# A change to a kernel

A Trainium2 kernel in raw Bass. Each change is traced through the code before it is run; then its result is given, and at the end why.

## The inputs

From the reference program:

~~~python
kernel_name = 'mk_gnn_resnorm_d1_gnn_r64_a9a081'
_drawn_inputs = setup_inputs
def setup_inputs(seed: int=0):
    np.random.seed(seed)
    _w = jnp.asarray
    def _rec_inputs():
        import jax
        import jax.numpy as jnp
        _gk = jax.random.key(seed)
        x = -0.000202 + 1 * jax.random.normal(jax.random.fold_in(_gk, 1), (100000, 64), jnp.float32)
        src = jax.random.randint(jax.random.fold_in(_gk, 2), (50000,), 0, 100000, jnp.int32)
        dst = jax.random.randint(jax.random.fold_in(_gk, 3), (50000,), 0, 100000, jnp.int32)
        _o = jnp.argsort(dst, stable=True)
        src = src[_o]
        dst = dst[_o]
        edge_attr_32 = -8.62073e-06 + 0.999901 * jax.random.normal(jax.random.fold_in(_gk, 12), (50000, 32), jnp.float32)
        return (x, src, dst, edge_attr_32)
    x, src, dst, edge_attr_32 = _rec_inputs()
    def _L0_gnn_setup():
        import jax, jax.numpy as jnp
        import numpy as np
        IN_DIM, E_DIM, OUT_DIM = (64, 32, 64)
        N_NODES, N_EDGES = (100000, 15625)
        NEG_SLOPE = 0.2
        key = jax.random.key(seed)
        ks = jax.random.split(key, 9)
        gain = float(np.sqrt(2.0))
        def xavier(k, shape):
            fan_out, fan_in = shape
            std = gain * np.sqrt(2.0 / (fan_in + fan_out))
            return jax.random.normal(k, shape, dtype=jnp.float32) * std
        nfeats = jax.random.normal(ks[0], (N_NODES, IN_DIM), dtype=jnp.float32)
        efeats = jax.random.normal(ks[1], (N_EDGES, E_DIM), dtype=jnp.float32)
        src = jax.random.randint(ks[2], (N_EDGES,), 0, N_NODES, dtype=jnp.int32)
        dst = jax.random.randint(ks[3], (N_EDGES,), 0, N_NODES, dtype=jnp.int32)
        proj_w = xavier(ks[4], (OUT_DIM, IN_DIM + E_DIM))
        attn_w = xavier(ks[5], (1, 2 * IN_DIM))
        attn_b = jnp.zeros((1,), dtype=jnp.float32)
        apply_w = xavier(ks[6], (OUT_DIM, IN_DIM + OUT_DIM))
        apply_b = jnp.zeros((OUT_DIM,), dtype=jnp.float32)
        return {'nfeats': nfeats, 'efeats': efeats, 'src': src, 'dst': dst, 'proj_w': proj_w, 'attn_w': attn_w, 'attn_b': attn_b, 'apply_w': apply_w, 'apply_b': apply_b}
    _L0_gnn_all = _L0_gnn_setup()
    _L0_gnn_in = {k: v for k, v in _L0_gnn_all.items() if k in ('proj_w', 'attn_w', 'attn_b', 'apply_w', 'apply_b')}
    del _L0_gnn_all
    return {'x': x, 'src': src, 'dst': dst, 'edge_attr_32': edge_attr_32, 'L0_gnn_proj_w': _L0_gnn_in['proj_w'], 'L0_gnn_attn_w': _L0_gnn_in['attn_w'], 'L0_gnn_attn_b': _L0_gnn_in['attn_b'], 'L0_gnn_apply_w': _L0_gnn_in['apply_w'], 'L0_gnn_apply_b': _L0_gnn_in['apply_b']}
def setup_inputs(seed=0):
    import zlib
    import numpy as np
    out = dict(_drawn_inputs(seed))
    spreads = {'L0_gnn_apply_b': (0.0, 0.1)}
    factors = {}
    for name, (base, spread) in spreads.items():
        noise = np.random.default_rng([zlib.crc32(name.encode()), seed]).standard_normal(out[name].shape)
        drawn = base * np.exp(spread * noise) if base else spread * noise
        out[name] = jnp.asarray(drawn.astype(out[name].dtype))
    for name, factor in factors.items():
        out[name] = (out[name] * factor).astype(out[name].dtype)
    return out
~~~

## The kernel

This version passes the check below. Parts that the changes do not touch are left out, as marked.

~~~python
import concourse.bass as bass
from concourse import mybir
from contextlib import ExitStack
FP32, BF16, I32 = mybir.dt.float32, mybir.dt.bfloat16, mybir.dt.int32
ALU, ACT, AX = mybir.AluOpType, mybir.ActivationFunctionType, mybir.AxisListType
# ... lines 6 to 12 stand in the diff
LAST_NODES = N_NODES - (NW - 1) * NPB
RING = 12
NSB = -(-NQ // 4)
WC = -(-NSB * 16 // 80) * 16
# ... lines 17 to 22 stand in the diff
def gnn_kernel(nc, x, src, dst, ef, proj_w, attn_w, attn_b, apply_w, apply_b, out):
    ef_scratch = nc.dram_tensor("ef_scratch", (NWP, P * FE), FP32, kind="Internal").ap()
# ... lines 25 to 30 stand in the diff
            return ctx.enter_context(nc.sbuf_tensor(name, shape, dt))
        def sem(name):
            return ctx.enter_context(nc.semaphore(name))
        bank = [ctx.enter_context(nc.psum_tensor(f"bank{i}", [P, 512], FP32)) for i in range(8)]
        iota_i = sb("iota_i", [P, NWP], I32)
        ident = sb("ident", [P, P])
        order_i = sb("order_i", [P, PW], I32)
        order = sb("order", [P, PW])
        node_i = sb("node_i", [P, 2], I32)
        node_id = sb("node_id", [P, 2])
        base_i = sb("base_i", [P, 5], I32)
        base = sb("base", [P, 5])
# ... lines 43 to 48 stand in the diff
        eps_col = sb("eps_col", [P, 1])
        proj_sb = sb("proj_sb", [F, FV])
        a1_twice = sb("a1_twice", [F, 2 * F])
        a2_sb = sb("a2_sb", [F, F])
        a2_t = sb("a2_t", [F, F])
        edge_w = sb("edge_w", [FV, P])
        node_w = sb("node_w", [P, 2 * F])
        attn_dst = sb("attn_dst", [P, PW])
        attn_b_col = sb("attn_b_col", [P, 1])
# ... lines 58 to 63 left out
        bias3 = sb("bias3", [3, 8 * F], BF16)
# ... lines 65 to 67 left out
        parity = sb("parity", [P, NWP, 2])
        src_col = sb("src_col", [P, NWP], I32)
        links = sb("links", [16, NSB, 3, P + 1], BF16)
        same = links[:, :, 0, :]
        apart = links[:, :, 1, :]
# ... lines 73 to 78 stand in the diff
        last_node = sb("last_node", [P, 1])
        block_key = sb("block_key", [P, 1])
        chunk_begin = sb("chunk_begin", [P, 1])
        chunk_edge = sb("chunk_edge", [P, 1])
# ... lines 83 to 123 left out
        def sb_early(name, shape, dt=FP32):
            return early.enter_context(nc.sbuf_tensor(name, shape, dt))
# ... lines 126 to 137 left out
        win_src_i = sb_early("win_src_i", [WC, 5, P], I32)
        win_src = sb_early("win_src", [WC, 5, P])
        win_dst = win_src
        local = sb_early("local", [WC, 5, P])
        local16 = sb_early("local16", [WC, 5, P], BF16)
# ... lines 143 to 151 stand in the diff
        span_i = sb("span_i", [P, NW], I32)
        rest = sb("rest", [P, NW])
        n_chunks = sb("n_chunks", [P, NW])
        ones_row = sb("ones_row", [P, NW])
        chunks_to = sb("chunks_to", [P, NW])
# ... lines 157 to 181 left out
        scale = sb("scale", [PW, 2])
# ... lines 183 to 197 left out
        vt_ps = bank[0][0:FV, :].rearrange("p (w e) -> p w e", w=4)
        xt_ps = bank[1][:, 0:4 * PW].rearrange("p (w n) -> p w n", w=4)
        y_ps = bank[2][:, 0:4 * (F + 1)].rearrange("p (w f) -> p w f", w=4)
# ... lines 201 to 206 stand in the diff
        s_iota = sem("s_iota")
        s_weights = [sem(f"s_weights{i}") for i in range(11)]
        s_ds = sem("s_ds")
# ... lines 210 to 233 left out
        s_gath = [sem(f"s_gath{i}") for i in range(RING)]
        s_ef = [sem(f"s_ef{i}") for i in range(RING)]
        s_x = [sem(f"s_x{i}") for i in range(RING)]
        s_loc = [sem(f"s_loc{i}") for i in range(4)]
        s_tr = sem("s_tr")
        s_cp = sem("s_cp")
        s_ys = sem("s_ys")
        s_ycp = sem("s_ycp")
        s_hot_t = sem("s_hot_t")
        s_parts = sem("s_parts")
# ... lines 244 to 256 left out
        s_stat = sem("s_stat")
        s_var = sem("s_var")
        s_ln = sem("s_ln")
# ... lines 260 to 265 stand in the diff
        s_fix = sem("s_fix")
        s_where = sem("s_where")
        s_c_src = sem("s_c_src")
# ... lines 269 to 301 left out
        def all_stored(eng):
            for slot in range(3):
                n = len(range(slot, NQ, 3))
                extra = NW - 4 * (NQ - 1) - 1 if (NQ - 1) % 3 == slot else 0
                eng.wait_ge(s_store[slot], 16 * (n + extra + 1))
# ... lines 307 to 323 left out
        def _(sp):
            for slot in range(3):
                sp.sem_inc(s_store[slot], 16)
            sp.sem_inc(s_norm, 4)
            sp.dma_start(dst_rows_i[:], dst.rearrange("(q e) -> q e", e=RE)).then_inc(s_weights[0], 16)
            sp.wait_ge(s_pad, 1)
            sp.dma_start(prev_i[1:RQ, :], dst[0:(RQ - 1) * RE].rearrange("(q e) -> q e", e=RE)[:, RE - 1:RE],
                         allow_slow_non_contiguous=True).then_inc(s_weights[1], 16)
# ... lines 332 to 335 left out
            sp.dma_start(edge_w[0:F, F:F + 1], attn_w[:, 0:F].rearrange("o f -> f o"),
                         allow_slow_non_contiguous=True).then_inc(s_weights[7], 16)
            sp.dma_start(attn_dst[0:F, 0:1], attn_w[:, F:2 * F].rearrange("o f -> f o"),
                         allow_slow_non_contiguous=True).then_inc(s_weights[8], 16)
            sp.dma_start(attn_dst[F:P, 1:2], attn_w[:, F:2 * F].rearrange("o f -> f o"),
                         allow_slow_non_contiguous=True).then_inc(s_weights[8], 16)
            sp.dma_start(attn_b_col[:], attn_b.unsqueeze(0).to_broadcast([P, 1])).then_inc(s_weights[9], 16)
            sp.dma_start(bias_f[:], apply_b.unsqueeze(0).to_broadcast([3, F])).then_inc(s_weights[10], 16)
            sp.wait_ge(s_starts, 1)
            sp.dma_start(first_scratch.rearrange("(c p) -> p c", c=5), first_edge[:],
                         allow_slow_non_contiguous=True).then_inc(s_first_out, 16)
            def edge_features(c):
                sp.wait_ge(s_wef, 16 * (c + 1))
                sp.dma_start(ef_scratch[c * WC:(c + 1) * WC, :], win_ef[:]).then_inc(s_wef_out, 16)
# ... lines 350 to 360 left out
            sp.dma_start(first_row[:], first_scratch.unsqueeze(0).to_broadcast([P, NWP])).then_inc(s_first_row, 16)
            def load(q, j):
# ... lines 363 to 366 left out
                if isinstance(q, int) and q == NQ - 1:
                    for w in range(NW - 4 * (NQ - 1)):
                        g = 4 * q + w
                        n_here = min(NPB, N_NODES - g * NPB)
                        sp.dma_start(x_sb[0:n_here // 2, j, w, :],
                                     x[g * NPB:g * NPB + n_here, :].rearrange("(p j) f -> p (j f)", j=2)
                                     ).then_inc(s_x[j], 16)
                else:
                    sp.dma_start(x_sb[:, j, :, :],
                                 x[bass.ds(q * (4 * NPB), 4 * NPB), :].rearrange("(w p j) f -> p w (j f)", w=4, j=2)
                                 ).then_inc(s_x[j], 16)
# ... lines 378 to 381 left out
                sp.dma_start(pair_b[:, j % 4, :],
                             pair_scratch[bass.ds(q * 4, 4), :].rearrange("w e -> (w e)").unsqueeze(0)
                             .to_broadcast([PW, 4 * P])).then_inc(s_loc[j % 4], 16)
            def step(q, j, i):
                if isinstance(q, int) and q in (4, 6, 8, 10):
# ... lines 387 to 392 stand in the diff
                    slot = (j - 13) % 3
                    sp.wait_ge(s_norm, m + 5)
                    if isinstance(m, int) and m == NQ - 1:
                        for w in range(NW - 4 * (NQ - 1)):
                            g = 4 * m + w
                            n_here = min(NPB, N_NODES - g * NPB)
                            sp.dma_start(out[g * NPB:g * NPB + n_here, :].rearrange("(p j) f -> p (j f)", j=2),
                                         out_sb[0:n_here // 2, slot, 2 * w:2 * w + 2, :]
                                         .rearrange("p c f -> p (c f)")).then_inc(s_store[slot], 16)
                    else:
                        sp.dma_start(out[bass.ds(m * (4 * NPB), 4 * NPB), :]
                                     .rearrange("(w p j) f -> p w (j f)", w=4, j=2),
                                     out_sb[:, slot, :, :].rearrange("p (w j) f -> p w (j f)", w=4)
                                     ).then_inc(s_store[slot], 16)
            load(0, 0)
            quads(sp, step, NQ - 1 + 13)
            all_stored(sp)
        @block.gpsimd
        def _(pool):
            nc.gpsimd.iota(iota_i[:, 0:P], pattern=[[1, P]], base=0, channel_multiplier=-1).then_inc(s_iota, 1)
# ... lines 413 to 418 stand in the diff
            pool.wait_ge(s_starts, 1)
            def edge_features(c):
                ge(pool, s_wef_out, 16 * c)
                pool.indirect_dma_start(out=win_ef[:], out_offset=None,
                                        in_=ef.rearrange("a b -> (a b)").unsqueeze(0),
                                        in_offset=bass.IndirectOffsetOnAxis(ap=start_ef[:, c:c + 1], axis=1)
                                        ).then_inc(s_wef, 16)
            edge_features(0)
            for c in range(5):
                pool.indirect_dma_start(out=win_src_i[:, c, :], out_offset=None, in_=src.unsqueeze(0),
                                        in_offset=bass.IndirectOffsetOnAxis(ap=start_i[:, c:c + 1], axis=1)
                                        ).then_inc(s_wsrc, 16)
            for c in range(5):
                pool.indirect_dma_start(out=win_dst_i[:, c, :], out_offset=None, in_=dst.unsqueeze(0),
                                        in_offset=bass.IndirectOffsetOnAxis(ap=start_i[:, c:c + 1], axis=1)
                                        ).then_inc(s_wdst, 16)
            def step(q, j, i):
# ... lines 436 to 441 left out
                ge(pool, s_tr, q - RING + 1)
                part(pool)
                for w in range(4):
                    pool.indirect_dma_start(out=v_sb[:, j, w, 0:F], out_offset=None, in_=x,
                                            in_offset=bass.IndirectOffsetOnAxis(
# ... lines 447 to 452 stand in the diff
                edge = pool.value_load(chunk_i[0:1, 0:1], min_val=0, max_val=N_EDGES - P)
                node = pool.value_load(chunk_i[0:1, 1:2], min_val=0, max_val=N_NODES - NPB)
                pool.dma_start(c_src[:], src[bass.ds(edge, P)].unsqueeze(1),
                               allow_slow_non_contiguous=True).then_inc(s_c_src, 16)
                pool.dma_start(c_x[:], x[bass.ds(node, NPB), :].rearrange("(p j) f -> p (j f)", j=2)
                               ).then_inc(s_c_x, 16)
                pool.dma_start(c_v[:, F:FV], ef[bass.ds(edge, P), :]).then_inc(s_c_ef, 16)
                pool.wait_ge(s_c_src, g * 16 + 16)
                part(pool)
                pool.indirect_dma_start(out=c_v[:, 0:F], out_offset=None, in_=x,
                                        in_offset=bass.IndirectOffsetOnAxis(ap=c_src[:, 0:1], axis=0)
# ... lines 464 to 475 left out
        def _(act):
            nc.scalar.preload_act_table_set("natural_log_exp_and_others")
            def step(q, j, i):
                a, m = q - 1, q - 13
                if is_quad(a):
                    act.wait_ge(s_ys, a + 1)
                    nc.scalar.copy(y_sb[:, (j - 1) % RING, :, :], y_ps).then_inc(s_ycp, 1)
                if is_quad(q):
# ... lines 484 to 487 left out
                    nc.scalar.copy(xt_sb[:, j, :, :], xt_ps).then_inc(s_cp, 1)
                    if j % 6 == 5 and not (isinstance(q, int) and q + 7 >= NQ):
                        act.wait_ge(s_setup, 1)
                        nc.scalar.copy(src_now[:, j // 6, :], src_col[:, bass.ds((q + 7) * 4, 24)]).then_inc(s_src, 1)
                if is_pair_step(q, j):
                    t, at = i * 6 + (j - 12) // 2, (j - 12) % 4
                    act.wait_ge(s_var, t * 3 + 3)
                    nc.scalar.activation(ln_var[:, at:at + 2, :], var64[:, at:at + 2, :], ACT.Ln,
                                         bias=eps_col[0:PW, :], scale=1.0 / F).then_inc(s_ln, 1)
                if is_pair_step(q, j):
                    act.wait_ge(s_ln, t * 2 + 1)
                    nc.scalar.activation(rstd[:, at:at + 2, :], ln_var[:, at:at + 2, :], ACT.Exp,
                                         scale=-0.5).then_inc(s_ln, 1)
                if is_quad(m):
                    act.wait_ge(s_shift, i * 6 + (j - 13) // 2 + 1)
                    slot, n = slot_round(j, i, 13, 3)
                    act.wait_ge(s_store[slot], 16 * n)
                    for b in range(8):
                        last = nc.scalar.activation(out_sb[:, slot, b, :], r_sb[:, (j - 13) % 4, b, :], ACT.Identity,
                                                    bias=shift[:, (j - 13) % 4, b:b + 1],
                                                    scale=rstd[:, (j - 13) % 4, b:b + 1])
                    last.then_inc(s_norm, 1)
                if is_batch_step(q, j, 3):
                    k = i * 3 + (j - 6) // 4
# ... lines 512 to 517 stand in the diff
                nc.scalar.activation(scale[:], drop[:], ACT.Exp)
                for half in range(2):
                    last = nc.scalar.activation(c_exp[:, half, :], c_logit[:, half, :], ACT.Exp,
                                                bias=minus_max[:, half:half + 1])
                last.then_inc(s_c_exp, 1)
# ... lines 523 to 526 left out
                nc.scalar.activation(c_rstd[:], c_ln[:], ACT.Exp, scale=-0.5).then_inc(s_c_rstd, 1)
            repair(act, fix)
        @block.tensor
        def _(pe):
# ... lines 531 to 535 left out
            nc.tensor.transpose(bank[0][:, 64:128], a1_twice[:], ident[0:F, 0:F]).then_inc(s_wt, 1)
            pe.wait_ge(s_a2t, 1)
            pe.wait_ge(s_weights[3], 16)
            nc.tensor.matmul(bank[1][0:FV, 0:F], proj_sb[:], a2_t[:], start=True, stop=True).then_inc(s_ew, 1)
# ... lines 540 to 549 left out
            nc.tensor.transpose(bank[3][:, 0:WC], win_src[:, 4, :], ident[0:WC, 0:WC]).then_inc(s_src_t, 1)
# ... lines 551 to 553 left out
            nc.tensor.transpose(bank[2][:, 0:WC], local[:, 4, :], ident[0:WC, 0:WC]).then_inc(s_loc_t, 1)
            pe.wait_ge(s_setup, 1)
            def step(q, j, i):
                a, b, c = q - 1, q - 2, q - 9
                if is_quad(a):
                    pe.wait_ge(s_cp, a + 1)
# ... lines 560 to 565 left out
                    for w in range(4):
                        at = 256 * ((j - 1) % 2) + 2 * w
                        last = nc.tensor.matmul(bank[5][0:PW, at:at + PW],
                                                xt_sb[:, (j - 1) % RING, w, :], attn_dst[:], start=True, stop=True)
                    last.then_inc(s_ys, 1)
                if is_quad(b):
                    pe.wait_ge(s_parts, b * 4 + 4)
# ... lines 573 to 576 left out
                    for w in range(4):
                        last = nc.tensor.matmul(ds_ps[:, kd, 4 * ((j - 2) % 4) + w, :],
# ... lines 579 to 581 left out
                    last.then_inc(s_score, 1)
                if is_batch_step(q, j, 3):
# ... lines 584 to 586 left out
                    nc.tensor.transpose(row_ps, logit_l[:], ident[:]).then_inc(s_row, 1)
                if is_batch_step(q, j, 5):
# ... lines 589 to 591 left out
                    nc.tensor.transpose(weight_ps, weight[:], ident[0:16, 0:16])
                    nc.tensor.transpose(sum_ps, seg_sum[:], ident[0:16, 0:16]).then_inc(s_col, 1)
                if is_quad(q):
                    pe.wait_ge(s_gath[j], i * 64 + 64)
                    pe.wait_ge(s_ef[j], i * 16 + 16)
# ... lines 597 to 603 stand in the diff
                if is_quad(c):
                    h = h_ps[(j - 9) % 2]
                    ge(pe, s_r, c - 1)
                    nc.tensor.matmul(h[0:PW, :], ones3[:, 0:PW], bias3[:], start=True, stop=False)
                    for w in range(4):
                        at = w * 2 * F
                        nc.tensor.matmul(h[0:PW, at:at + 2 * F], xt_sb[:, (j - 9) % RING, w, :], node_w[:],
                                         start=False, stop=False)
                        if w == 0:
                            pe.wait_ge(s_hot, c + 1)
                        last = nc.tensor.matmul(h[0:PW, at:at + 2 * F], hot[:, (j - 9) % 2, w, :],
# ... lines 615 to 621 stand in the diff
            def fix(g):
                pe.wait_ge(s_c_x, g * 16 + 16)
                nc.tensor.transpose(bank[1][:, 0:PW], c_x[:], ident[0:PW, 0:PW])
                pe.wait_ge(s_c_gath, g * 16 + 16)
                pe.wait_ge(s_c_ef, g * 16 + 16)
                nc.tensor.transpose(bank[1][0:FV, P:2 * P], c_v[:], ident[:]).then_inc(s_c_tr, 1)
# ... lines 628 to 635 left out
                for half in range(2):
                    last = nc.tensor.transpose(bank[1][:, half * PW:(half + 1) * PW], c_weight[:, half, :],
                                               ident[0:PW, 0:PW])
                last.then_inc(s_c_wt, 1)
                pe.wait_ge(s_c_wcp, g + 1)
                for half in range(2):
                    last = nc.tensor.matmul(bank[4][0:PW, half * F:(half + 1) * F], c_weight_t[:, half, :], c_y[:],
                                            start=True, stop=True)
                last.then_inc(s_c_z, 1)
            repair(pe, fix)
        @block.vector
        def _(dve):
            steps = [0]
            def done(ins):
                steps[0] += 1
                ins.then_inc(s_ds, 1)
                dve.wait_ge(s_ds, steps[0])
            nc.vector.memset(prev_i[:], -1)
            nc.vector.memset(edge_w[:], 0.0)
            nc.vector.memset(attn_dst[:], 0.0).then_inc(s_pad, 1)
            nc.vector.memset(ones_col[:], 1.0)
            dve.wait_ge(s_iota, 1)
# ... lines 658 to 664 stand in the diff
            nc.vector.tensor_copy(part_f[:], part_i[:])
            nc.vector.tensor_copy(starts[:], iota_i[:])
            for s in range(2):
# ... lines 668 to 672 left out
            nc.vector.tensor_tensor(holds[:], holds[:], above_last[:], ALU.subtract).then_inc(s_holds, 1)
# ... lines 674 to 691 left out
            nc.vector.tensor_scalar(start_ef[:], start_f[:], float(FE), None, ALU.mult).then_inc(s_starts, 1)
# ... lines 693 to 700 left out
            for k in range(3):
                last = nc.vector.tensor_scalar(pick[:, k:k + 1], part_f[0:3, :], float(k), None, ALU.is_equal)
# ... lines 703 to 718 left out
            for c in range(5):
                last = nc.vector.tensor_scalar(local[:, c, :], win_dst[:, c, :], base[0:WC, c:c + 1], -1.0,
                                               ALU.subtract, ALU.max)
            done(last)
            nc.vector.tensor_scalar(local[:], local[:], float(NPB), None, ALU.min).then_inc(s_local, 1)
            dve.wait_ge(s_local, 1)
            nc.vector.tensor_copy(local16[:], local[:]).then_inc(s_local16, 1)
# ... lines 726 to 734 left out
            done(nc.vector.tensor_copy(pair_col_i[:], local_col[:]))
            done(nc.vector.tensor_scalar(pair_col_i[:], pair_col_i[:], 1, None, ALU.arith_shift_right))
            done(nc.vector.tensor_copy(pair_col[:], pair_col_i[:]))
# ... lines 738 to 746 stand in the diff
                                                 ALU.subtract))
                elif n == 2:
# ... lines 749 to 769 stand in the diff
                                                 accum_out=block_no[:]))
                    then(nc.vector.tensor_scalar(block_node[:], block_no[:], float(NPB), None, ALU.mult))
                elif n == 2:
                    then(nc.vector.tensor_scalar(rest[:], starts[:, 0:NW], block_node[:], None, ALU.is_equal))
                elif n == 3:
# ... lines 775 to 777 left out
                else:
                    nc.vector.tensor_scalar(chunk_node[:], block_node[:], float(N_NODES - NPB), None, ALU.min)
                    then(nc.vector.scalar_tensor_tensor(chunk_begin[:], chunk_no[:], float(P), block_key[:],
                                                        ALU.mult, ALU.add))
                    nc.vector.tensor_scalar(chunk_no[:], chunk_no[:], 1.0, None, ALU.add)
# ... lines 783 to 788 stand in the diff
                                             ALU.is_equal))
                nc.vector.tensor_scalar(apart, same, -1.0, 1.0, ALU.mult, ALU.add)
                done(nc.vector.tensor_scalar(wall, same, -1.0, BIG, ALU.add, ALU.mult))
            def step(q, j, i):
# ... lines 793 to 803 stand in the diff
                    k, at = i * 6 + (j - 12) // 2, (j - 12) % 4
                    mine = [v[:, at:at + 2, :] for v in (halves, mean2, moment, spread, var64)]
                    if n == 1:
# ... lines 807 to 817 left out
                    else:
                        dve.wait_ge(s_var, k * 3 + 2)
                        nc.vector.tensor_tensor(mine[4], mine[3], mine[2], ALU.add).then_inc(s_var, 1)
                if j % 2 == 1 and is_quad(q - 13):
                    k, at = i * 6 + (j - 13) // 2, (j - 13) % 4
                    dve.wait_ge(s_ln, k * 2 + 2)
                    nc.vector.scalar_tensor_tensor(shift[:, at:at + 2, :], mean2[:, at:at + 2, :], -0.5,
                                                   rstd[:, at:at + 2, :], ALU.mult, ALU.mult).then_inc(s_shift, 1)
# ... lines 826 to 832 left out
                if is_quad(c):
                    kc, at = (j - 9) // 4, 4 * ((j - 9) % 4)
                    dve.wait_ge(s_alpha, i * 3 + kc + 1)
                    nc.vector.tensor_tensor(y2[:, (j - 9) % 2, :, :, :],
# ... lines 837 to 839 left out
                                            ALU.mult).then_inc(s_hot, 1)
                variance(2)
                if is_quad(a):
                    slot, n = slot_round(j, i, 1, 4)
                    dve.wait_ge(s_loc[slot], n * 16)
                    ge(dve, s_score, a - 1)
                    nc.vector.tensor_scalar(hot_t[:, (j - 1) % 2, :], pair_b[:, slot, :], part_f[0:PW, :], None,
                                            ALU.is_equal).then_inc(s_hot_t, 1)
                variance(3)
                if is_quad(e):
                    dve.wait_ge(s_h, e + 1)
                    dve.wait_ge(s_norm, e + 1)
                    nc.vector.scalar_tensor_tensor(r_sb[:, (j - 10) % 4, :, :].rearrange("p c f -> p (c f)"),
                                                   h_ps[(j - 10) % 2][0:PW, :], 0.0,
                                                   x_sb[:, (j - 10) % RING, :, :].rearrange("p w f -> p (w f)"),
                                                   ALU.max, ALU.add).then_inc(s_r, 1)
# ... lines 856 to 858 left out
                def moments(first, end):
# ... lines 860 to 865 left out
                    if end == 8:
                        last.then_inc(s_stat, 1)
                def split(n):
                    if not is_quad(a):
                        return
                    if n == 0:
                        dve.wait_ge(s_ys, a + 1)
                        nc.vector.tensor_copy(part16[0], scores).then_inc(s_parts, 1)
                        return
                    dve.wait_ge(s_parts, a * 4 + n)
# ... lines 876 to 1089 left out
~~~

## The check

Each version is built for the chip and then run in the instruction-level simulator with its race detector on. The run must end, and the outputs must be finite and agree with the reference within bounds. A version can fail by a data race, a semaphore race, a deadlock, NaN or inf, wrong values, a read of memory that it has not written, or a refusal by the build. The simulator fills memory that was never written with NaN and refuses most reads of bytes that still belong to an earlier tile.

## Change 1, to the kernel above

~~~diff
--- before.py
+++ after.py
@@ -6,7 +6,7 @@
 P = 128
 N_NODES, N_EDGES, F, FE = 100000, 50000, 64, 32
 FV = F + FE
-NPB = 192
+NPB = 224
 PW = NPB // 2
 NW = -(-N_NODES // NPB)
 NQ = -(-NW // 4)
@@ -17,6 +17,8 @@
 NWP = 5 * WC
 RE = 400
 RQ = N_EDGES // RE
+OT = 2
+NO_NODE = 2 * N_NODES
 BIG = 1.0e30
 EPS = 1.0e-5
 LEAK = 0.2
@@ -25,6 +27,7 @@
     pair_scratch = nc.dram_tensor("pair_scratch", (NWP, P), BF16, kind="Internal").ap()
     local_scratch = nc.dram_tensor("local_scratch", (NWP, P), BF16, kind="Internal").ap()
     first_scratch = nc.dram_tensor("first_scratch", (NWP,), FP32, kind="Internal").ap()
+    margin_scratch = nc.dram_tensor("margin_scratch", (NWP,), FP32, kind="Internal").ap()
     ctx = ExitStack()
     with ctx:
         def sb(name, shape, dt=FP32):
@@ -43,6 +46,8 @@
         starts = sb("starts", [P, NWP])
         part_i = sb("part_i", [P, 1], I32)
         part_f = sb("part_f", [P, 1])
+        slot_i = sb("slot_i", [P, OT], I32)
+        slot = sb("slot", [P, OT])
         pair_col_i = iota_i
         ones_col = sb("ones_col", [P, 1])
         ones3 = sb("ones3", [3, P], BF16)
@@ -73,6 +78,10 @@
         wall = links[:, :, 2, :]
         links_now = sb("links_now", [16, 3, P + 1], BF16)
         first_row = sb("first_row", [P, NWP])
+        margin = sb("margin", [WC, 5])
+        margin_row = sb("margin_row", [P, NWP])
+        o_edge = sb("o_edge", [P, OT], I32)
+        o_valid = sb("o_valid", [P, OT])
         chunk_no = sb("chunk_no", [P, 1])
         block_no = sb("block_no", [P, 1])
         block_node = sb("block_node", [P, 1])
@@ -143,9 +152,43 @@
         pair_i = win_dst_i
         pair16 = sb_early("pair16", [WC, 5, P], BF16)
         batch_local = sb_early("batch_local", [16, NSB, P], BF16)
+        like_last = sb_early("like_last", [WC, 5, P])
         start_ef = sb_early("start_ef", [WC, 5], I32)
         win_ef = sb_early("win_ef", [WC, P * FE])
         early.close()
+        over = sb("over", [P, NW])
+        o_to = sb("o_to", [P, NW])
+        o_key = sb("o_key", [P, NW])
+        hard = sb("hard", [P, NW])
+        o_block = sb("o_block", [P, OT])
+        o_node = sb("o_node", [P, OT])
+        o_from = sb("o_from", [P, OT])
+        o_src = sb("o_src", [P, OT], I32)
+        o_dst_i = sb("o_dst_i", [P, OT], I32)
+        o_dst = sb("o_dst", [P, OT])
+        o_row_i = sb("o_row_i", [P, OT], I32)
+        o_wide = sb("o_wide", [P, OT, P])
+        o_v = sb("o_v", [P, OT, FV])
+        o_x = sb("o_x", [P, OT, F])
+        o_vt = sb("o_vt", [FV, OT, P])
+        o_xt = sb("o_xt", [F, OT, P])
+        o_mask = sb("o_mask", [P, OT, OT * P])
+        o_wall = sb("o_wall", [P, OT, OT * P])
+        o_logit = sb("o_logit", [P, OT])
+        o_leaky = sb("o_leaky", [P, OT])
+        o_max = sb("o_max", [P, OT])
+        o_drop = sb("o_drop", [P, OT])
+        o_weight = sb("o_weight", [P, OT])
+        o_yw = sb("o_yw", [P, OT, F + 1])
+        o_node_part = sb("o_node_part", [P, OT, F])
+        o_rcp = sb("o_rcp", [P, OT])
+        o_h = sb("o_h", [P, OT, F])
+        o_r = sb("o_r", [P, OT, F])
+        o_stats = sb("o_stats", [P, OT, 6])
+        o_moments = sb("o_moments", [P, OT, 2])
+        o_ln = sb("o_ln", [P, OT])
+        o_rstd = sb("o_rstd", [P, OT])
+        o_out = sb("o_out", [P, OT, F])
         n_edges = sb("n_edges", [P, NW])
         crowded = sb("crowded", [P, NW])
         begin = sb("begin", [P, NW])
@@ -201,6 +244,12 @@
         h_ps = [bank[3], bank[4]]
         sd_ps = bank[5][0:PW, :].rearrange("p (r c) -> p r c", r=2)[:, :, 0:8]
         ds_ps = bank[6][:, 0:288].rearrange("p (r w c) -> p r w c", r=3, w=16)
+        o_vt_ps = bank[0][0:FV, 0:OT * P]
+        o_xt_ps = bank[0][0:F, OT * P:2 * OT * P]
+        o_prod_ps = bank[1].rearrange("p (t c) -> p t c", t=OT)
+        o_z_ps = bank[2][:, 0:OT * P].rearrange("p (t c) -> p t c", t=OT)
+        o_key_ps = bank[5][:, 0:OT * P]
+        o_logit_ps = bank[5][:, OT * P:2 * OT * P]
         row_ps = bank[7][0:16, 0:P]
         weight_ps = bank[7][:, P:P + 16]
         sum_ps = bank[7][:, P + 16:P + 32]
@@ -260,6 +309,30 @@
         s_shift = sem("s_shift")
         s_norm = sem("s_norm")
         s_store = [sem(f"s_store{i}") for i in range(3)]
+        s_margin = sem("s_margin")
+        s_margin_out = sem("s_margin_out")
+        s_margin_row = sem("s_margin_row")
+        s_o_edge = sem("s_o_edge")
+        s_o_src = sem("s_o_src")
+        s_o_dst = sem("s_o_dst")
+        s_o_ef = sem("s_o_ef")
+        s_o_vx = sem("s_o_vx")
+        s_o_x = sem("s_o_x")
+        s_o_key = sem("s_o_key")
+        s_o_key_row = sem("s_o_key_row")
+        s_o_tr = sem("s_o_tr")
+        s_o_cp = sem("s_o_cp")
+        s_o_prod = sem("s_o_prod")
+        s_o_logit = sem("s_o_logit")
+        s_o_logit_row = sem("s_o_logit_row")
+        s_o_max = sem("s_o_max")
+        s_o_exp = sem("s_o_exp")
+        s_o_yw = sem("s_o_yw")
+        s_o_z = sem("s_o_z")
+        s_o_var = sem("s_o_var")
+        s_o_ln = sem("s_o_ln")
+        s_o_out = sem("s_o_out")
+        s_o_store = sem("s_o_store")
         s_first_out = sem("s_first_out")
         s_first_row = sem("s_first_row")
         s_total = sem("s_total")
@@ -387,6 +460,14 @@
                     edge_features(q // 2 - 1)
                 if isinstance(q, int) and q == RING - 1:
                     sp.wait_ge(s_wef_out, 80)
+                if isinstance(q, int) and q == 3:
+                    sp.wait_ge(s_margin, 1)
+                    sp.dma_start(margin_scratch.rearrange("(c p) -> p c", c=5), margin[:],
+                                 allow_slow_non_contiguous=True).then_inc(s_margin_out, 16)
+                if isinstance(q, int) and q == 5:
+                    sp.wait_ge(s_margin_out, 16)
+                    sp.dma_start(margin_row[:], margin_scratch.unsqueeze(0).to_broadcast([P, NWP])
+                                 ).then_inc(s_margin_row, 16)
                 load(q + 1, (j + 1) % RING)
                 m = q - 13
                 if is_quad(m):
@@ -413,6 +494,7 @@
             nc.gpsimd.iota(order_i[:], pattern=[[1, PW]], base=0, channel_multiplier=0).then_inc(s_iota, 1)
             nc.gpsimd.iota(node_i[:], pattern=[[1, 2]], base=0, channel_multiplier=2).then_inc(s_iota, 1)
             nc.gpsimd.iota(base_i[:], pattern=[[NPB * WC, 5]], base=0, channel_multiplier=NPB).then_inc(s_iota, 1)
+            nc.gpsimd.iota(slot_i[:], pattern=[[P, OT]], base=0, channel_multiplier=1).then_inc(s_iota, 1)
             nc.gpsimd.iota(part_i[:], pattern=[[0, 1]], base=0, channel_multiplier=1).then_inc(s_iota, 1)
             pool.wait_ge(s_ident, 1)
             nc.gpsimd.iota(iota_i[:], pattern=[[NPB, NWP]], base=0, channel_multiplier=0).then_inc(s_iota, 1)
@@ -447,6 +529,35 @@
                                                 ap=src_now[:, j // 6, 4 * (j % 6) + w:4 * (j % 6) + w + 1], axis=0)
                                             ).then_inc(s_gath[j], 16)
             quads(pool, step, NQ - 1)
+            pool.wait_ge(s_o_edge, 1)
+            for t in range(OT):
+                pool.indirect_dma_start(out=o_dst_i[:, t:t + 1], out_offset=None, in_=dst.unsqueeze(1),
+                                        in_offset=bass.IndirectOffsetOnAxis(ap=o_edge[:, t:t + 1], axis=0)
+                                        ).then_inc(s_o_dst, 16)
+                pool.indirect_dma_start(out=o_src[:, t:t + 1], out_offset=None, in_=src.unsqueeze(1),
+                                        in_offset=bass.IndirectOffsetOnAxis(ap=o_edge[:, t:t + 1], axis=0)
+                                        ).then_inc(s_o_src, 16)
+            for t in range(OT):
+                pool.indirect_dma_start(out=o_v[:, t, F:FV], out_offset=None, in_=ef,
+                                        in_offset=bass.IndirectOffsetOnAxis(ap=o_edge[:, t:t + 1], axis=0)
+                                        ).then_inc(s_o_ef, 16)
+            pool.wait_ge(s_o_dst, 16 * OT)
+            for t in range(OT):
+                pool.indirect_dma_start(out=o_x[:, t, :], out_offset=None, in_=x,
+                                        in_offset=bass.IndirectOffsetOnAxis(ap=o_dst_i[:, t:t + 1], axis=0)
+                                        ).then_inc(s_o_x, 16)
+            pool.wait_ge(s_o_src, 16 * OT)
+            for t in range(OT):
+                pool.indirect_dma_start(out=o_v[:, t, 0:F], out_offset=None, in_=x,
+                                        in_offset=bass.IndirectOffsetOnAxis(ap=o_src[:, t:t + 1], axis=0)
+                                        ).then_inc(s_o_vx, 16)
+            pool.wait_ge(s_o_out, 1)
+            all_stored(pool)
+            for t in range(OT):
+                pool.indirect_dma_start(out=out, out_offset=bass.IndirectOffsetOnAxis(ap=o_row_i[:, t:t + 1], axis=0),
+                                        in_=o_out[:, t, :], in_offset=None, bounds_check=N_NODES - 1,
+                                        oob_is_err=False).then_inc(s_o_store, 16)
+            pool.wait_ge(s_o_store, 16 * OT)
             def fix(g):
                 pool.wait_ge(s_where, g + 1)
                 part(pool)
@@ -512,6 +623,18 @@
                     act.wait_ge(s_soft, k * 6 + 3)
                     ge(act, s_col, k)
                     nc.scalar.activation(weight[:], shifted[:], ACT.Exp).then_inc(s_exp, 1)
+                if isinstance(q, int) and q == NQ + 4:
+                    act.wait_ge(s_o_tr, 1)
+                    nc.scalar.copy(o_vt[:].rearrange("p t e -> p (t e)"), o_vt_ps)
+                    nc.scalar.copy(o_xt[:].rearrange("p t e -> p (t e)"), o_xt_ps).then_inc(s_o_cp, 1)
+                if isinstance(q, int) and q == NQ + 7:
+                    act.wait_ge(s_o_max, 1)
+                    nc.scalar.activation(o_weight[:], o_drop[:], ACT.Exp).then_inc(s_o_exp, 1)
+                if isinstance(q, int) and q == NQ + 10:
+                    act.wait_ge(s_o_var, 1)
+                    nc.scalar.activation(o_ln[:], o_moments[:, :, 1], ACT.Ln, bias=eps_col[:]).then_inc(s_o_ln, 1)
+                    act.wait_ge(s_o_ln, 1)
+                    nc.scalar.activation(o_rstd[:], o_ln[:], ACT.Exp, scale=-0.5).then_inc(s_o_ln, 1)
             quads(act, step, NQ - 1 + 13)
             def fix(g):
                 act.wait_ge(s_c_max, g + 1)
@@ -597,7 +720,8 @@
                     ge(pe, s_cp, q)
                     for w in range(4):
                         nc.tensor.transpose(vt_ps[:, w, :], v_sb[:, j, w, :], ident[:])
-                    pe.wait_ge(s_x[j], i * 16 + 16)
+                    rows = NW - 4 * (NQ - 1) if isinstance(q, int) and q == NQ - 1 else 1
+                    pe.wait_ge(s_x[j], i * 16 + 16 * rows)
                     for w in range(4):
                         last = nc.tensor.transpose(xt_ps[:, w, :], x_sb[:, j, w, :], ident[0:PW, 0:PW])
                     last.then_inc(s_tr, 1)
@@ -615,7 +739,50 @@
                                                 y2[:, (j - 9) % 2, w, :, :].rearrange("p j f -> p (j f)"),
                                                 start=False, stop=(w == 3))
                     last.then_inc(s_h, 1)
+                if isinstance(q, int) and q == NQ + 3:
+                    pe.wait_ge(s_parts, 4 * NQ)
+                    pe.wait_ge(s_o_key, 1)
+                    for t in range(OT):
+                        last = nc.tensor.transpose(o_key_ps[:, t * P:(t + 1) * P], o_wide[:, t, :], ident[:])
+                    last.then_inc(s_o_key_row, 1)
+                if isinstance(q, int) and q == NQ + 4:
+                    pe.wait_ge(s_cp, NQ)
+                    pe.wait_ge(s_o_ef, 16 * OT)
+                    pe.wait_ge(s_o_vx, 16 * OT)
+                    pe.wait_ge(s_o_x, 16 * OT)
+                    for t in range(OT):
+                        nc.tensor.transpose(o_vt_ps[:, t * P:(t + 1) * P], o_v[:, t, :], ident[:])
+                    for t in range(OT):
+                        last = nc.tensor.transpose(o_xt_ps[:, t * P:(t + 1) * P], o_x[:, t, :], ident[:])
+                    last.then_inc(s_o_tr, 1)
+                if isinstance(q, int) and q == NQ + 5:
+                    pe.wait_ge(s_o_cp, 1)
+                    for t in range(OT):
+                        nc.tensor.matmul(o_prod_ps[:, t, 0:F], o_vt[:, t, :], edge_w[:, 0:F], start=True, stop=True)
+                        nc.tensor.matmul(o_prod_ps[:, t, F:F + 1], o_vt[:, t, :], edge_w[:, F:F + 1],
+                                         start=True, stop=False)
+                        nc.tensor.matmul(o_prod_ps[:, t, F:F + 1], o_xt[:, t, :], attn_dst[0:F, 0:1],
+                                         start=False, stop=True)
+                        nc.tensor.matmul(o_prod_ps[:, t, F + 1:2 * F + 1], o_xt[:, t, :], node_w[0:F, 0:F],
+                                         start=True, stop=False)
+                        last = nc.tensor.matmul(o_prod_ps[:, t, F + 1:2 * F + 1], ones3[:, 0:P], bias3[:, 0:F],
+                                                start=False, stop=True)
+                    last.then_inc(s_o_prod, 1)
+                if isinstance(q, int) and q == NQ + 6:
+                    pe.wait_ge(s_o_logit, 1)
+                    for t in range(OT):
+                        last = nc.tensor.transpose(o_logit_ps[:, t * P:(t + 1) * P], o_wide[:, t, :], ident[:])
+                    last.then_inc(s_o_logit_row, 1)
+                if isinstance(q, int) and q == NQ + 8:
+                    pe.wait_ge(s_ycp, NQ)
+                    pe.wait_ge(s_o_yw, 1)
+                    for t in range(OT):
+                        for u in range(OT):
+                            last = nc.tensor.matmul(o_z_ps[:, t, 0:F + 1], o_mask[:, u, t * P:(t + 1) * P],
+                                                    o_yw[:, u, :], start=(u == 0), stop=(u == OT - 1))
+                    last.then_inc(s_o_z, 1)
             quads(pe, step, NQ - 1 + 9)
+            pe.wait_ge(s_o_out, 1)
             pe.wait_ge(s_cp, NQ)
             pe.wait_ge(s_parts, 4 * NQ)
             pe.wait_ge(s_r, NQ)
@@ -658,7 +825,8 @@
             nc.vector.tensor_copy(ident[:], iota_i[:, 0:P]).then_inc(s_ident, 1)
             dve.wait_ge(s_ident, 1)
             nc.vector.tensor_scalar(ident[:], ident[:], 0.0, None, ALU.is_equal).then_inc(s_ident, 1)
-            dve.wait_ge(s_iota, 6)
+            dve.wait_ge(s_iota, 7)
+            nc.vector.tensor_copy(slot[:], slot_i[:])
             nc.vector.tensor_copy(order[:], order_i[:])
             nc.vector.tensor_copy(node_id[:], node_i[:])
             nc.vector.tensor_copy(base[:], base_i[:])
@@ -738,9 +906,13 @@
             done(nc.vector.scalar_tensor_tensor(parity[:, :, 1], pair_col[:], -2.0, local_col[:],
                                                 ALU.mult, ALU.add))
             nc.vector.tensor_scalar(parity[:, :, 0], parity[:, :, 1], -1.0, 1.0, ALU.mult, ALU.add)
+            done(nc.vector.tensor_tensor(like_last[:], local[:], local[:, :, P - 1:P].to_broadcast([WC, 5, P]),
+                                         ALU.is_equal))
+            nc.vector.tensor_reduce(margin[:], like_last[:], AX.X, ALU.add).then_inc(s_margin, 1)
             def chunk_table(n):
                 if n == 1:
                     dve.wait_ge(s_first_row, 16)
+                    dve.wait_ge(s_margin_row, 16)
                     nc.vector.memset(ones_row[:], 1.0)
                     nc.vector.tensor_copy(begin[:], first_row[:, 0:NW])
                     done(nc.vector.tensor_tensor(n_edges[:], first_row[:, 1:NW + 1], first_row[:, 0:NW],
@@ -749,21 +921,49 @@
                     nc.vector.tensor_copy(begin[:, NW - 1:NW], first_row[:, NW - 2:NW - 1])
                     done(nc.vector.tensor_scalar(crowded[:], n_edges[:], float(P), None, ALU.is_gt))
                 elif n == 3:
+                    done(nc.vector.scalar_tensor_tensor(over[:], n_edges[:], float(-P), margin_row[:, 0:NW],
+                                                        ALU.add, ALU.add))
+                elif n == 4:
+                    done(nc.vector.tensor_tensor(over[:], over[:], crowded[:], ALU.mult))
+                elif n == 5:
+                    done(nc.vector.tensor_tensor_scan(o_to[:], ones_row[:], over[:], 0.0, ALU.mult, ALU.add))
+                elif n == 6:
+                    nc.vector.tensor_tensor(o_key[:], first_row[:, 1:NW + 1], o_to[:], ALU.subtract)
+                    done(nc.vector.tensor_scalar(hard[:], o_to[:], float(OT * P), None, ALU.is_gt))
+                elif n == 7:
+                    done(nc.vector.tensor_tensor(hard[:], hard[:], crowded[:], ALU.mult))
+                elif n == 8:
                     done(nc.vector.scalar_tensor_tensor(span_i[:], first_row[:, 1:NW + 1], float(P - 1), begin[:],
                                                         ALU.add, ALU.subtract))
-                elif n == 4:
+                elif n == 9:
                     done(nc.vector.tensor_scalar(span_i[:], span_i[:], 7, None, ALU.arith_shift_right))
-                elif n == 5:
-                    done(nc.vector.tensor_tensor(n_chunks[:], span_i[:], crowded[:], ALU.mult))
-                elif n == 6:
+                elif n == 10:
+                    done(nc.vector.tensor_tensor(n_chunks[:], span_i[:], hard[:], ALU.mult))
+                elif n == 11:
                     done(nc.vector.tensor_tensor_scan(chunks_to[:], ones_row[:], n_chunks[:], 0.0, ALU.mult,
                                                       ALU.add))
                     nc.vector.tensor_copy(total_i[:], chunks_to[:, NW - 1:NW]).then_inc(s_total, 1)
-                elif n == 7:
+                elif n == 12:
                     done(nc.vector.tensor_tensor(rest[:], n_chunks[:], chunks_to[:], ALU.subtract))
-                elif n == 8:
+                elif n == 13:
                     nc.vector.memset(chunk_no[:], 0.0)
                     done(nc.vector.scalar_tensor_tensor(key[:], rest[:], float(P), begin[:], ALU.mult, ALU.add))
+                elif n == 14:
+                    for t in range(OT):
+                        last = nc.vector.tensor_scalar(over[:], o_to[:], slot[:, t:t + 1], None, ALU.is_le, ALU.add,
+                                                       accum_out=o_block[:, t:t + 1])
+                    done(last)
+                    nc.vector.tensor_scalar(o_valid[:], o_block[:], float(NW), None, ALU.is_lt)
+                    done(nc.vector.tensor_scalar(o_node[:], o_block[:], float(NPB), None, ALU.mult))
+                elif n == 15:
+                    for t in range(OT):
+                        done(nc.vector.scalar_tensor_tensor(over[:], starts[:, 0:NW], o_node[:, t:t + 1], o_key[:],
+                                                            ALU.is_equal, ALU.mult))
+                        done(nc.vector.tensor_reduce(o_from[:, t:t + 1], over[:], AX.X, ALU.add))
+                elif n == 16:
+                    done(nc.vector.tensor_tensor(o_from[:], o_from[:], slot[:], ALU.add))
+                    nc.vector.tensor_scalar(o_edge[:], o_from[:], float(N_EDGES - 1), None, ALU.min
+                                            ).then_inc(s_o_edge, 1)
             def where(then, n):
                 if n == 1:
                     then(nc.vector.tensor_scalar(rest[:], chunks_to[:], chunk_no[:], None, ALU.is_le, ALU.add,
@@ -783,6 +983,63 @@
                     then(nc.vector.tensor_scalar(chunk_edge[:], chunk_begin[:], float(N_EDGES - P), None, ALU.min))
                     nc.vector.tensor_copy(chunk_i[:, 0:1], chunk_edge[:])
                     nc.vector.tensor_copy(chunk_i[:, 1:2], chunk_node[:]).then_inc(s_where, 1)
+            def crowded_edges(n):
+                if n == 2:
+                    dve.wait_ge(s_o_dst, 16 * OT)
+                    done(nc.vector.tensor_copy(o_dst[:], o_dst_i[:]))
+                    done(nc.vector.scalar_tensor_tensor(o_dst[:], o_dst[:], float(-NO_NODE), o_valid[:],
+                                                        ALU.add, ALU.mult))
+                    done(nc.vector.tensor_scalar(o_dst[:], o_dst[:], float(NO_NODE), None, ALU.add))
+                    nc.vector.tensor_copy(o_row_i[:], o_dst[:])
+                    nc.vector.tensor_copy(o_wide[:], o_dst[:].unsqueeze(2).to_broadcast([P, OT, P])
+                                          ).then_inc(s_o_key, 1)
+                elif n == 4:
+                    dve.wait_ge(s_o_key_row, 1)
+                    for t in range(OT):
+                        last = nc.vector.tensor_scalar(o_mask[:, t, :], o_key_ps, o_dst[:, t:t + 1], None,
+                                                       ALU.is_equal)
+                    done(last)
+                    done(nc.vector.tensor_scalar(o_wall[:], o_mask[:], -1.0, BIG, ALU.add, ALU.mult))
+                elif n == 5:
+                    dve.wait_ge(s_o_prod, 1)
+                    done(nc.vector.tensor_scalar(o_logit[:], o_prod_ps[:, :, F], attn_b_col[:], None, ALU.add))
+                    nc.vector.tensor_copy(o_node_part[:], o_prod_ps[:, :, F + 1:2 * F + 1])
+                    done(nc.vector.scalar_tensor_tensor(o_leaky[:], o_logit[:], LEAK, o_logit[:],
+                                                        ALU.mult, ALU.max))
+                    nc.vector.tensor_copy(o_wide[:], o_leaky[:].unsqueeze(2).to_broadcast([P, OT, P])
+                                          ).then_inc(s_o_logit, 1)
+                elif n == 6:
+                    dve.wait_ge(s_o_logit_row, 1)
+                    done(nc.vector.tensor_tensor(o_wall[:], o_wall[:],
+                                                 o_logit_ps.unsqueeze(1).to_broadcast([P, OT, OT * P]), ALU.add))
+                    done(nc.vector.tensor_reduce(o_max[:], o_wall[:], AX.X, ALU.max))
+                    nc.vector.tensor_tensor(o_drop[:], o_leaky[:], o_max[:], ALU.subtract).then_inc(s_o_max, 1)
+                elif n == 7:
+                    dve.wait_ge(s_o_exp, 1)
+                    for t in range(OT):
+                        nc.vector.tensor_scalar(o_yw[:, t, 0:F], o_prod_ps[:, t, 0:F], o_weight[:, t:t + 1], None,
+                                                ALU.mult)
+                    nc.vector.tensor_copy(o_yw[:, :, F], o_weight[:]).then_inc(s_o_yw, 1)
+                elif n == 9:
+                    dve.wait_ge(s_o_z, 1)
+                    done(nc.vector.reciprocal(o_rcp[:], o_z_ps[:, :, F]))
+                    for t in range(OT):
+                        last = nc.vector.scalar_tensor_tensor(o_h[:, t, :], o_z_ps[:, t, 0:F], o_rcp[:, t:t + 1],
+                                                              o_node_part[:, t, :], ALU.mult, ALU.add)
+                    done(last)
+                    done(nc.vector.scalar_tensor_tensor(o_r[:], o_h[:], 0.0, o_x[:], ALU.max, ALU.add))
+                    for t in range(OT):
+                        last = nc.vector.bn_stats(o_stats[:, t, :], o_r[:, t, :])
+                    done(last)
+                    for t in range(OT):
+                        last = nc.vector.bn_aggr(o_moments[:, t, :], o_stats[:, t, :])
+                    last.then_inc(s_o_var, 1)
+                elif n == 11:
+                    dve.wait_ge(s_o_ln, 2)
+                    for t in range(OT):
+                        last = nc.vector.tensor_scalar(o_out[:, t, :], o_r[:, t, :], o_moments[:, t, 0:1],
+                                                       o_rstd[:, t:t + 1], ALU.subtract, ALU.mult)
+                    last.then_inc(s_o_out, 1)
             def link():
                 dve.wait_ge(s_batch_local, 16)
                 done(nc.vector.tensor_tensor(same[:, :, 1:P], batch_local[:, :, 1:P], batch_local[:, :, 0:P - 1],
@@ -793,11 +1050,13 @@
                 a, c, e = q - 1, q - 9, q - 10
                 if isinstance(q, int) and q == 3:
                     link()
-                if isinstance(q, int) and 3 < q < RING:
-                    chunk_table(q - 3)
-                if isinstance(q, int) and q == RING - 1:
+                if isinstance(q, int) and 8 <= q < 2 * RING:
+                    chunk_table(q - 7)
+                if isinstance(q, int) and q == 2 * RING - 1:
                     for n in range(1, 6):
                         where(done, n)
+                if isinstance(q, int) and NQ + 2 <= q:
+                    crowded_edges(q - NQ)
                 def variance(n):
                     if not is_pair_step(q, j):
                         return
~~~

### Trace

1. Hunks in order.
- NPB 192→224, so PW 112, NW=ceil(100000/224)=447, NQ=112, NSB=28, WC=96, NWP=480.
- OT=2 and NO_NODE=200000 are added, with `margin_scratch`, `slot_i`/`slot`, `margin`, `margin_row`, `o_edge` and `o_valid`.
- `like_last` joins the early stack; the late `o_*` tables follow `early.close()`.
- PSUM views are added over banks 0, 1, 2 and 5, plus 24 semaphores.
- SP stores margins at q=3 and broadcasts them at q=5.
- Pool gets a seventh iota, gathers for the overflow edges, and a scatter to `out`.
- ACT gets blocks at q=NQ+4, NQ+7 and NQ+10.
- PE waits for `16 * rows` on `s_x`, gets blocks at NQ+3 to NQ+6 and NQ+8, and waits on `s_o_out` after its steps.
- DVE waits for 7 iotas, computes margins, spreads `chunk_table` over q=8..23, and calls `crowded_edges(q - NQ)` near the top of `step` from q=NQ+2.

2. Geometry. `xt_ps` takes 4·112=448 of 512 columns. The last quad, 111, holds 447−444=3 blocks, so SP issues three loads on `s_x[3]` (111=9·12+3). PE waits for 9·16+16·3=192, which equals 9·16 earlier plus 48. `all_stored` adds extra=2. The block counts agree.

3. Iotas. The old wait of 6 covers six iotas; `slot_i` makes seven and DVE waits for 7. `slot` is reused as a local name inside `step` and `all_stored`, which are separate function scopes, so the tensor stays visible to `chunk_table`.

4. Margins. `like_last` compares `local` with its last column, `done` closes that write, and the reduce increments `s_margin`. The scratch layout "(c p)" with c=5 matches that of `first_scratch`. SP waits for `s_margin_out` 16 before the broadcast, and DVE waits for `s_margin_row` at q=8. SP at q=5 needs nothing from DVE at q=8, so no cycle appears there.

5. Overflow arithmetic. For a slot s in block b, the edge is first_row[b+1]−o_to[b]+s, covering exactly the last `over` edges. Free slots get o_block=447, o_node=100128, which matches no start, so `o_from` is 0 and the edge is s; their row becomes 200000 and `bounds_check` drops it. Blocks above 256 slots remain `hard` and go to the repair after `s_o_store`. The values look right.

6. Late buffers over early ones. `ones_row` is written at q=8 while `win_ef` is still in use until SP's q=11 wait. By the printed sizes the late tables before it hold about 29 KB. Early lines 126 to 137 are left out, so the start of `win_ef` cannot be formed and this stays open.

7. PSUM. Bank 5 is reused after `s_parts` reaches 448, bank 0 after `s_cp` 112, and bank 2 after `s_ycp` 112. In bank 1, each group finishes before the next `start=True`; the Trainium skill on PSUM says such a start clears bits, not data, so finished groups keep their sums. These accesses are ordered.

8. Question: can the new cross-engine waits be met in the order in which each engine issues them? The engines run their steps in program order, and a wait blocks what follows on its engine. NQ=112, so the interesting steps are 114 to 123, while the old pipeline still runs: quads c=q−9 and m=q−13 remain valid there.

9. DVE q=114 waits for `s_o_dst`; Pool issues those gathers after its q=111 and after `s_o_edge`, set at DVE q=23. That closes. DVE q=116 (n=4) waits for `s_o_key_row`, which PE raises at q=115 after its h block for c=106. That block needs `pe.wait_ge(s_hot, c + 1)` = 107, made by DVE at q=115. DVE has left step 115 by then, so it closes.

10. DVE q=117 (n=5): `crowded_edges` starts with `dve.wait_ge(s_o_prod, 1)`. It is called before `def variance`, ahead of everything else that the step does for its quads. The only increment of `s_o_prod` printed is in PE's block `q == NQ + 5`, that is 117, placed after `last.then_inc(s_h, 1)`.

11. PE at q=117 first runs `if is_quad(c)` with c=108, below 112 and so valid. At w=0 it executes `pe.wait_ge(s_hot, c + 1)`, a wait for 109. On DVE, c is also `q - 9`; the increment `ALU.mult).then_inc(s_hot, 1)` lies inside `if is_quad(c)`, one per quad. Quad 0 at q=9 brings it to 1, quad 107 at q=116 to 108, and quad 108 at q=117 to 109. That 109th increment stands below the `crowded_edges(5)` call in the same DVE step.

12. So DVE, in step 117, waits for `s_o_prod` from PE; PE, in step 117, waits for `s_hot` 109 from DVE, further down the same DVE step. Could an earlier increment break the loop? Lines 837 to 839 are left out but lie inside one `tensor_tensor` over `y2`, which itself ends in `s_hot`; PE's count c+1 needs one increment per quad, for every quad before. Nothing printed pre-increments `s_hot`. The cycle holds on every schedule.

13. A second test of the same kind. At q=119 (i=9, j=11), ACT's norm for m=106 waits for `s_shift` ≥ 9·6+(−2)//2+1=54. DVE's shift at q=119 has k=53 and gives the 54th increment, below `crowded_edges(7)`, which waits for `s_o_exp`. ACT raises `s_o_exp` only after the norm block of step 119. This is a second cycle of the same shape, behind the first and resting wholly on printed lines.

14. The two scatter DMAs to `out` carry no wait between them and may name one row twice with equal data. They follow `s_o_out`, which DVE would raise only at q=123, so they would not be reached.

15. Weighing: the open overlay in step 6 is only possible; the same-step wait cycle at q=117 is certain, with another at q=119. The expected failure is that DVE and PE stop for ever once the tail begins: a deadlock.

Verdict before the run: it deadlocks (chance of passing: 4 in 100).

### Result

The version failed with a data race.

~~~text
RaceCondition: Single-core race (core 0)
WRITE(over) without proper synchronization with prior op WRITE(over) which is DVE instruction #403, but this WRITE is only synchronized with DVE instructions through #399.
Prior Instruction I-5169 : DVE TensorScalarPtr out=[dt.float32@over_set:[[447, 128], [1, 447]], dt.float32@o_block_set:[[2, 128], [1, 1]]] in=[dt.float32@o_to_set:[[447, 128], [1, 447]], dt.float32@slot_set:[[2, 128], [1, 1]]] op0=AluOpType.is_le reverse0=False op1=AluOpType.add reverse1=False apply_transpose=False is_tensor_scalar_addr=False is_scalar_tensor_tensor=False is_tensor_tensor_scan=False negate_second_output=False 
Current Instruction I-5170 : DVE TensorScalarPtr out=[dt.float32@over_set:[[447, 128], [1, 447]], dt.float32@o_block_set+1:[[2, 128], [1, 1]]] in=[dt.float32@o_to_set:[[447, 128], [1, 447]], dt.float32@slot_set+1:[[2, 128], [1, 1]]] op0=AluOpType.is_le reverse0=False op1=AluOpType.add reverse1=False apply_transpose=False is_tensor_scalar_addr=False is_scalar_tensor_tensor=False is_tensor_tensor_scan=False negate_second_output=False  update:S[s_ds]++1
~~~

## Trying a fix

No trace step names this race. Prior I-5169 (#403) and current I-5170 are the two passes of the added loop at `n == 14`: each writes all of `over`, for `o_block` columns 0 and 1, but `done(last)` follows only the second. The current write is synchronized only through #399. Each pass needs its own `done`. The two scatters in Pool show a like slip: both can write one row of `out`, with no wait between them, so the wait moves into that loop. Behind the race stands the cycle of steps 10 to 13: `crowded_edges` waits at the top of DVE's step, ahead of the `s_hot` and `s_shift` increments that PE and ACT need first. Calling it after `variance(3)` puts both increments ahead of it.

~~~diff
--- before.py
+++ after.py
@@ -558,5 +558,5 @@
                                         in_=o_out[:, t, :], in_offset=None, bounds_check=N_NODES - 1,
                                         oob_is_err=False).then_inc(s_o_store, 16)
-            pool.wait_ge(s_o_store, 16 * OT)
+                pool.wait_ge(s_o_store, 16 * (t + 1))
             def fix(g):
                 pool.wait_ge(s_where, g + 1)
@@ -951,7 +951,6 @@
                 elif n == 14:
                     for t in range(OT):
-                        last = nc.vector.tensor_scalar(over[:], o_to[:], slot[:, t:t + 1], None, ALU.is_le, ALU.add,
-                                                       accum_out=o_block[:, t:t + 1])
-                    done(last)
+                        done(nc.vector.tensor_scalar(over[:], o_to[:], slot[:, t:t + 1], None, ALU.is_le, ALU.add,
+                                                     accum_out=o_block[:, t:t + 1]))
                     nc.vector.tensor_scalar(o_valid[:], o_block[:], float(NW), None, ALU.is_lt)
                     done(nc.vector.tensor_scalar(o_node[:], o_block[:], float(NPB), None, ALU.mult))
@@ -1056,6 +1055,4 @@
                     for n in range(1, 6):
                         where(done, n)
-                if isinstance(q, int) and NQ + 2 <= q:
-                    crowded_edges(q - NQ)
                 def variance(n):
                     if not is_pair_step(q, j):
@@ -1106,4 +1103,6 @@
                                             ALU.is_equal).then_inc(s_hot_t, 1)
                 variance(3)
+                if isinstance(q, int) and NQ + 2 <= q:
+                    crowded_edges(q - NQ)
                 if is_quad(e):
                     dve.wait_ge(s_h, e + 1)
~~~

Each write of `over` now completes before the next, and the second scatter starts after 16 counts of the first. At 117 and 118 PE gets its `s_hot` before DVE waits for PE; at 119 ACT gets shift 54 first. PE's `s_r` need is met one DVE step earlier. The left-out DVE lines and the overlay of late tables on early ones remain the risk, since the tail has not yet run. Chance of passing: 72 in 100.

The patched version passed the check.

The pass confirms that the version builds, ends and agrees with the reference, but not on a chip, where the patched version was not run. The patch cures the reported race and, by the code, the traced cycle. For the race the added `done` supplies order alone; by the code, no value that the kernel goes on to read changes. No run tested the moved call or the scatter wait alone. That wait orders two scatters whose repeated rows hold equal data, so for the values in `out` it may be more order than needed. One scatter can still name a row twice.

## Why change 1 failed

The rule comes from the message: this checker wants two DVE writes to the same bytes ordered by a wait or an explicit drain, even in program order on one engine. The branch is new, so nothing ordered its two trips before. The older `accum_out` use in `where` writes `rest` once and passes through `then`.

The code suggests no harm to a chip from this pair. What the loop leaves in `over` is not read: the next branch rewrites it, after a `done`, before reducing it. The wanted sums go to different columns (chip not run).

The trace in hindsight. Step 5 is the miss. It worked out what `o_block` should hold, but did not ask where the main output beside `accum_out=o_block[:, t:t + 1]` goes. The printed `over[:]` carries no `t`.

Step 15 also ranked wrongly: branch 14 runs at q=21, from `chunk_table(q - 7)`, long before q=117. Step 8 goes too far for `c`: with NQ=112, `q - 9` is a quad only up to q=120, not to 123. Both cycles lie inside that range.

The cycles of steps 10 to 13 still follow from the printed lines, read with the step numbering that the left-out `quads` is taken to give, so the words "wholly on printed lines" in step 13 say too much. The failing run stopped before reaching them. The patched version passed with both removed by one moved call, so no run shows them by themselves.

Step 14 noted the repeated rows and that their data are equal. The patched version orders the two scatters, but repeats within one scatter still rest on that equality.

To carry over. When a change adds an unrolled loop of DVE instructions, check every output, and with `accum_out` the main output as well as the accumulator: if every trip writes the same bytes of a scratch tile, this checker wants a wait or an explicit drain between trips, not only after the last.
